# A change to a kernel

A Trainium2 kernel in raw Bass. Each change is traced through the code before it is run; then its result is given, and at the end why.

## The inputs

From the reference program:

~~~python
kernel_name = 'mk_gnn_preln_d1_gnn_r8_b2c915'
_drawn_inputs = setup_inputs
def setup_inputs(seed: int=0):
    np.random.seed(seed)
    _w = jnp.asarray
    def _rec_inputs():
        import jax
        import jax.numpy as jnp
        _gk = jax.random.key(seed)
        x = -0.000202 + 1 * jax.random.normal(jax.random.fold_in(_gk, 1), (6250, 128), jnp.float32)
        src = jax.random.randint(jax.random.fold_in(_gk, 2), (100000,), 0, 6250, jnp.int32)
        dst = jax.random.randint(jax.random.fold_in(_gk, 3), (100000,), 0, 6250, jnp.int32)
        _o = jnp.argsort(dst, stable=True)
        src = src[_o]
        dst = dst[_o]
        edge_attr_128 = 9.41057e-06 + 1 * jax.random.normal(jax.random.fold_in(_gk, 11), (100000, 128), jnp.float32)
        return (x, src, dst, edge_attr_128)
    x, src, dst, edge_attr_128 = _rec_inputs()
    def _L0_gnn_setup():
        import jax, jax.numpy as jnp
        import numpy as np
        ALPHA = 0.2
        N_NODES = 6250
        N_EDGES = 200000
        IN_F = 128
        OUT_F = 128
        key = jax.random.key(seed)
        k1, k2, k3, k4, k5 = jax.random.split(key, 5)
        x = jax.random.normal(k1, (N_NODES, IN_F), dtype=jnp.float32)
        edge = jax.random.randint(k2, (2, N_EDGES), 0, N_NODES, dtype=jnp.int64)
        edge_embed = jax.random.normal(k3, (N_EDGES, OUT_F), dtype=jnp.float32)
        a = jax.random.normal(k4, (OUT_F, IN_F + OUT_F), dtype=jnp.float32) * (1.414 * np.sqrt(2.0 / (OUT_F + IN_F + OUT_F)))
        a_2 = jax.random.normal(k5, (1, OUT_F), dtype=jnp.float32) * (1.414 * np.sqrt(2.0 / (1 + OUT_F)))
        return {'x': x, 'edge': edge, 'edge_embed': edge_embed, 'a': a, 'a_2': a_2}
    _L0_gnn_all = _L0_gnn_setup()
    _L0_gnn_in = {k: v for k, v in _L0_gnn_all.items() if k in ('a', 'a_2')}
    del _L0_gnn_all
    return {'x': x, 'src': src, 'dst': dst, 'edge_attr_128': edge_attr_128, 'L0_gnn_a': _L0_gnn_in['a'], 'L0_gnn_a_2': _L0_gnn_in['a_2']}
def setup_inputs(seed=0):
    import zlib
    import numpy as np
    out = dict(_drawn_inputs(seed))
    spreads = {}
    factors = {}
    for name, (base, spread) in spreads.items():
        noise = np.random.default_rng([zlib.crc32(name.encode()), seed]).standard_normal(out[name].shape)
        drawn = base * np.exp(spread * noise) if base else spread * noise
        out[name] = jnp.asarray(drawn.astype(out[name].dtype))
    for name, factor in factors.items():
        out[name] = (out[name] * factor).astype(out[name].dtype)
    return out
~~~

## The kernel

This version passes the check below. Parts that the changes do not touch are left out, as marked.

~~~python
from contextlib import ExitStack
import numpy as np
import concourse.bass as bass
from concourse import mybir
ALU = mybir.AluOpType
ACT = mybir.ActivationFunctionType
F32 = mybir.dt.float32
BF16 = mybir.dt.bfloat16
I16 = mybir.dt.int16
I32 = mybir.dt.int32
U32 = mybir.dt.uint32
AX_X = mybir.AxisListType.X
ENGINE = mybir.EngineType
P = 128
NODES, EDGES, FEAT = 6250, 100000, 128
EPS = 1e-5
SLOPE = 0.2
TINY = 1e-12
WINDOWS = -(-NODES // P)
BUCKETS = WINDOWS + 1
LAST_ROWS = NODES - (WINDOWS - 1) * P
COLS = EDGES // P
TAIL = EDGES - COLS * P
GT = 8
RG = 7
RT = GT * RG
ROUNDS = -(-(COLS + 1) // RT)
TILES = ROUNDS * RT
GROUPS = ROUNDS * RG
LAST_FULL = COLS - (GROUPS - 1) * GT
CHUNKS = [2, 4, 4, 2, 2]
assert sum(CHUNKS) == ROUNDS and RT >= BUCKETS - 1
FIRST = [sum(CHUNKS[:c]) for c in range(len(CHUNKS))]
STEP_ROUND = [FIRST[c] + c for c in range(len(CHUNKS))]
STEP_ROUNDS = ROUNDS + len(CHUNKS)
STEPS = STEP_ROUNDS * RG
MAXT = max(CHUNKS) * RT
SLOTS = 2 * RG
ROW = FEAT + 4
PROB, SRC = FEAT, FEAT + 1
SPAN = 9
ACT_PAIRS = 4
BB = 10
ADD_LAG = 2
PER_BANK = 3
NO_CHECK = "the table's entries are clamped on chip"
FETCH = 5
AHEAD = 4
BLOCKS = -(-TILES // P)
PLAN = [
    ("count", 0), ("stats",), ("rank", 0), ("nodes",), ("feed", 0, 1), ("feed", 1, 1), ("feed", 2, 12),
    ("count", 1), ("rank", 1), ("feed", 14, 12), ("count", 2), ("feed", 26, 4), ("rank", 2),
    ("feed", 30, 5), ("count", 3), ("rank", 3), ("feed", 35, 7), ("count", 4), ("rank", 4), ("feed", 42, 4),
    ("pairs", 0, 0, 3, 46, 4), ("pairs", 1, 0, 5, 58, 4), ("pairs", 2, 0, 5, 78, 4),
    ("pairs", 3, 0, 3, 98, 0), ("pairs", 4, 0, 3, 98, 0),
]
def stretches(c, r0, r1):
    cuts = {r0, r1} | {r for r in (CHUNKS[c] - 1, CHUNKS[c]) if r0 < r < r1}
    if c == 0 and r0 == 0:
        cuts.add(1)
    cuts = sorted(cuts)
    return list(zip(cuts, cuts[1:]))
def run_feeds(engine, g0, n, feed_group):
    if n == 1:
        feed_group(g0)
    else:
        with engine.Fori(g0, g0 + n) as g:
            feed_group(g)
def run_pairs(engine, c, r0, r1, g0, per, step, feed_group):
    after = {(j + 1) * RG // per - 1: j for j in range(per)}
    for lo, hi in stretches(c, r0, r1):
        def body(r):
            for k in range(RG):
                step(c, r, k)
                if k in after:
                    feed_group(g0 - per * r0 + per * r + after[k])
        if hi - lo == 1:
            body(lo)
        else:
            with engine.Fori(lo, hi) as r:
                body(r)
def early(c):
    return 0 < c < len(CHUNKS) - 1
def hot_buffer(k):
    return 2 if k == RG - 1 else k % 2
def gnn_kernel(nc, x, src, edge_attr, a, a_2, out):
    ctx = ExitStack()
    with ctx:
        def sb(name, shape, dt):
            return ctx.enter_context(nc.sbuf_tensor(name, shape, dt))
        def sem(name):
            return ctx.enter_context(nc.semaphore(name))
        ordered = nc.dram_tensor("ordered_rows", [TILES * P, ROW], F32, kind="Internal").ap()
        self_part = nc.dram_tensor("self_part", [P, WINDOWS * ROW], F32, kind="Internal").ap()
        places = nc.dram_tensor("places", [TILES, P], BF16, kind="Internal").ap()
        feed = sb("feed", [P, SLOTS * GT * ROW], F32)
        back = sb("back", [P, SLOTS * GT * ROW], F32)
        acc = sb("acc", [P, (BUCKETS + SPAN - 1) * ROW], F32)
# ... lines 99 to 109 left out
        src16 = sb("src16", [P, TILES], I16)
        bucket = sb("bucket", [P, TILES], BF16)
        dest = sb("dest", [P, SLOTS * GT], U32)
        junk = sb("junk", [P, GT, P], F32)
# ... lines 114 to 118 left out
        below = sb("below", [P, P], BF16)
        above = sb("above", [P, P], BF16)
        ones_bf = sb("ones_bf", [P, P], BF16)
        zeros = sb("zeros", [1, PER_BANK * (FEAT + 1)], BF16)
        lane = sb("lane", [P, 1], F32)
        bucket_no = sb("bucket_no", [P, BUCKETS], F32)
        ends = sb("ends", [P, BUCKETS + 1], BF16)
        shift = sb("shift", [P, BUCKETS], F32)
        first_pair = sb("first_pair", [BUCKETS, 2], F32)
        first_pair_i = sb("first_pair_i", [BUCKETS, 1], I32)
        edge_score = sb("edge_score", [P, GT], F32)
        node_part = sb("node_part", [P, GT], F32)
        zed = sb("zed", [P, GT], F32)
# ... lines 132 to 134 left out
        rstd = sb("rstd", [P, WINDOWS], F32)
        denom = sb("denom", [P, WINDOWS], F32)
        inv = sb("inv", [P, WINDOWS], F32)
        kept = sb("kept", [P, WINDOWS], F32)
        pair_no = sb("pair_no", [P, MAXT + RT], I16)
        psum_set = sb("psum_set", [65, MAXT + RT + GT], I16)
        half = back[:, :].bitcast(BF16)
        hot = half[:, 0:BUCKETS * MAXT]
        count = half[:, BUCKETS * MAXT:2 * BUCKETS * MAXT]
# ... lines 144 to 154 left out
        placeT = hots[:, 20:24, :].bitcast(BF16).rearrange("p c f -> p (c f)")[:, 0:BLOCKS * P]
        stats = feed[:, (SLOTS * GT - 3) * ROW:(SLOTS * GT - 3) * ROW + 6 * WINDOWS]
        psum = ctx.enter_context(nc.psum_tensor("psum", [P, 8 * 512], F32))
        psum_sets = psum[:, 0:6 * 512].rearrange("p (s b f) -> p s b f", s=2, b=3)
        SCORES, RANKS = 6, 7
        def bank(b, lo, n, rows=P):
            return psum[0:rows, b * 512 + lo:b * 512 + lo + n]
        names = """x_loaded a_loaded src_loaded pool_set released landed fed vec hots_done ends_done shift_done picks_done picks_added
            started_done pairs_done table_done place_made placeT_done placeT_copied place_stored
            weights_step weights_copied stats_done mean_done var_done std_done rstd_done centred_done
            centredT_done centredT_copied self_done self_copied self_saved parts_done acc_zero
            edge_dots place_hot_done window_copied selected zed_done node_scores leaky_done prob_done tagged act_hot dve_hot dist_done
            step_done acc_done scaled_done scaledT_done scaledT_copied out_ready self_added result_done
            final_loaded stored""".split()
        (x_loaded, a_loaded, src_loaded, pool_set, released, landed, fed, vec, hots_done, ends_done, shift_done, picks_done, picks_added,
         started_done, pairs_done, table_done, place_made, placeT_done, placeT_copied, place_stored,
         weights_step, weights_copied, stats_done, mean_done, var_done, std_done, rstd_done, centred_done,
         centredT_done, centredT_copied, self_done, self_copied, self_saved, parts_done, acc_zero,
         edge_dots, place_hot_done, window_copied, selected, zed_done, node_scores, leaky_done, prob_done, tagged, act_hot, dve_hot, dist_done,
         step_done, acc_done, scaled_done, scaledT_done, scaledT_copied, out_ready, self_added, result_done,
         final_loaded, stored) = (sem(n) for n in names)
        load_sem = [sem(f"load{k}") for k in range(RG)]
        place_sem = [sem(f"place{k}") for k in range(RG)]
        scattered = [sem(f"scattered{k}") for k in range(RG)]
        back_sem = [sem(f"back{k}") for k in range(RG)]
        feed_g = feed[:, :].rearrange("p (g r) -> p g r", r=GT * ROW)
        back_g = back[:, :].rearrange("p (g r) -> p g r", r=GT * ROW)
        edge_cols = edge_attr[0:COLS * P, :].rearrange("(p t) f -> p t f", t=COLS)
        ordered_g = ordered.rearrange("(g p u) r -> g p (u r)", p=P, u=GT)
        acc_w = acc[:, :].rearrange("p (w r) -> p w r", r=ROW)
        fin_x = feed[:, WINDOWS * ROW:2 * WINDOWS * ROW].rearrange("p (w r) -> p w r", r=ROW)
        stage = hots[:, 0:RG, :]
        stageT = hots[:, RG:2 * RG, :]
        def x_windows(dst):
            whole = x[0:(WINDOWS - 1) * P, :].rearrange("(w p) f -> p w f", p=P)
            return ((dst[:, 0:WINDOWS - 1, 0:FEAT], whole),
                    (dst[0:LAST_ROWS, WINDOWS - 1, 0:FEAT], x[(WINDOWS - 1) * P:NODES, :]))
        HOT, PRODUCT, ADD = 0, 32, 64
        LAST_WIN, LAST_SLOT = (BUCKETS - 1) * ROW, (SLOTS * GT - 1) * ROW
        MOST = {HOT: (LAST_WIN, LAST_SLOT), PRODUCT: (LAST_SLOT, 5 * 512 + (PER_BANK - 1) * (FEAT + 1)),
                ADD: (LAST_WIN, LAST_SLOT)}
        def load_pairs(engine, S, what, lo, n):
            got = []
            for at in range(2 * lo, 2 * (lo + n), 10):
                _, vals = nc.values_load_multi_w_load_instructions(
                    table[what:what + 1, bass.ds(S * (2 * GT) + at, min(10, 2 * (lo + n) - at))], engines=[engine],
                    min_val=0, max_val=max(MOST[what]), skip_runtime_bounds_check_because=NO_CHECK)
                got += vals
            first, second = (
                [nc.s_assert_within(v, 0, most, skip_runtime_bounds_check_because=NO_CHECK) for v in got[e::2]]
                for e, most in enumerate(MOST[what]))
            return first, second
        def step_no(c, r, k):
            return (STEP_ROUND[c] + r) * RG + k
        def row_tags(slot):
            return feed_g[:, bass.ds(slot, 1), :].rearrange("p g (u r) -> p (g u) r", r=ROW)
        block = ctx.enter_context(nc.Block())
        @block.sync
        def _(sp):
            def load(g, slot, k):
                sp.dma_start(row_tags(slot)[:, :, 0:FEAT], edge_cols[:, bass.ds(g * GT, GT), :])\
                  .then_inc(load_sem[k], 16)
            def load_places(g, k):
                rows = places[bass.ds(g * GT, GT), :].rearrange("(a t) p -> a (t p)", a=1)
                sp.dma_start(place_rows[:, k, :], rows.to_broadcast([P, GT * P])).then_inc(place_sem[k], 16)
            sp.dma_start(src_row[:, 0:COLS], src[0:COLS * P].rearrange("(p t) -> p t", t=COLS)).then_inc(src_loaded, 16)
            sp.wait_ge(pool_set, 1)
# ... lines 222 to 236 left out
            def pass_on(r, k, first, last=False):
                g = r * RG + k
                sp.wait_ge(load_sem[k], 16 * (r + 1))
                sp.wait_ge(place_sem[k], 16 * (r + 1))
                sp.sem_inc(landed, 1)
                if last and k + AHEAD >= RG:
                    return
                if not first or k + AHEAD >= RG:
                    sp.wait_ge(leaky_done, g + AHEAD - RG + 1)
                load_places(g + AHEAD, (k + AHEAD) % RG)
# ... lines 247 to 272 left out
            sp.wait_ge(self_saved, 16)
            sp.dma_start(feed[:, 0:WINDOWS * ROW], self_part).then_inc(final_loaded, 16)
            for dst, part in x_windows(fin_x):
                sp.dma_start(dst, part).then_inc(final_loaded, 16)
            out_w = out[0:(WINDOWS - 1) * P, :].rearrange("(w p) f -> p w f", p=P)
            for i in range(WINDOWS // RG):
                sp.wait_ge(result_done, RG * (i + 1))
                n = RG if i < WINDOWS // RG - 1 else RG - 1
                sp.dma_start(out_w[:, RG * i:RG * i + n, :], fin_x[:, RG * i:RG * i + n, 0:FEAT]).then_inc(stored, 16)
# ... lines 282 to 284 left out
        def _(pool):
            pool.memset(src_row[:, COLS:TILES], WINDOWS * P).then_inc(pool_set, 1)
            pool.memset(acc_w[:, :, FEAT:ROW], 0.0).then_inc(pool_set, 1)
            pool.memset(acc_w[:, WINDOWS - 1, 0:FEAT], 0.0).then_inc(pool_set, 1)
            pool.iota(bucket_no[:, :], [[1, BUCKETS]], base=0, channel_multiplier=0,
                      allow_small_or_imprecise_dtypes=True).then_inc(pool_set, 1)
            pool.iota(lane[:, :], [[1, 1]], base=0, channel_multiplier=1,
                      allow_small_or_imprecise_dtypes=True).then_inc(pool_set, 1)
            pool.memset(below[:, :], 1.0).then_inc(pool_set, 1)
            pool.memset(above[:, :], 1.0).then_inc(pool_set, 1)
            pool.memset(ident[:, :], 0.0).then_inc(pool_set, 1)
            pool.memset(ident_bf[:, :], 0.0).then_inc(pool_set, 1)
            pool.memset(ones_bf[:, :], 1.0).then_inc(pool_set, 1)
            pool.memset(ones_row, 1.0).then_inc(pool_set, 1)
            pool.memset(ends[:, :], 0.0).then_inc(pool_set, 1)
            pool.memset(eps_col[:, :], EPS).then_inc(pool_set, 1)
            pool.memset(score_parts[:, :, :], 0.0).then_inc(pool_set, 1)
            pool.memset(zeros[:, :], 0.0).then_inc(pool_set, 1)
            pool.wait_ge(pool_set, 15)
            pool.affine_select(out=below[:, :], in_=below[:, :], compare_op=ALU.is_gt, fill=0.0, base=0,
                               pattern=[[1, P]], channel_multiplier=-1).then_inc(pool_set, 1)
            pool.affine_select(out=above[:, :], in_=above[:, :], compare_op=ALU.is_gt, fill=0.0, base=0,
                               pattern=[[-1, P]], channel_multiplier=1).then_inc(pool_set, 1)
            for m in (ident, ident_bf):
                pool.affine_select(out=m[:, :], in_=m[:, :], compare_op=ALU.not_equal, fill=1.0, base=0,
                                   pattern=[[-1, P]], channel_multiplier=1).then_inc(pool_set, 1)
            pool.iota(pair_no[:, :], [[1, MAXT + RT]], base=0, channel_multiplier=0,
                      allow_small_or_imprecise_dtypes=True).then_inc(pool_set, 1)
            pool.iota(psum_set[:, 0:(MAXT + RT) // (2 * GT) * 2 * GT], [[0, (MAXT + RT) // (2 * GT)], [3 * 512, 2], [0, GT]],
                      base=0, channel_multiplier=0, allow_small_or_imprecise_dtypes=True).then_inc(pool_set, 1)
            pool.iota(psum_set[:, (MAXT + RT) // (2 * GT) * 2 * GT:], [[3 * 512, (GT + (MAXT + RT) % (2 * GT)) // GT], [0, GT]],
                      base=0, channel_multiplier=0, allow_small_or_imprecise_dtypes=True).then_inc(pool_set, 1)
            tags = feed[:, :].rearrange("p (n r) -> p n r", r=ROW)
            pool.memset(tags[:, :, FEAT:ROW], 0.0).then_inc(pool_set, 1)
            pool.iota(node_id[:, :], [[P, BUCKETS], [1, ROW]], base=0, channel_multiplier=0,
                      allow_small_or_imprecise_dtypes=True).then_inc(pool_set, 1)
            def scatter_round(r, parity):
                for k in range(RG):
                    slot = parity * RG + k
                    pool.wait_ge(fed, r * RG + k + 1)
                    if not isinstance(r, int) or r > 0:
                        pool.wait_ge(scattered[k], r * (16 * GT))
                    pool.sem_inc(released, 1)
                    for u in range(GT):
                        n = slot * GT + u
                        pool.indirect_dma_start(
                            out=ordered, out_offset=bass.IndirectOffsetOnAxis(ap=dest[:, n:n + 1], axis=0),
                            in_=feed[:, n * ROW:(n + 1) * ROW], in_offset=None,
                        ).then_inc(scattered[k], 16)
            scatter_round(0, 0)
            scatter_round(1, 1)
            with pool.Fori(1, ROUNDS // 2) as i:
                scatter_round(2 * i, 0)
                scatter_round(2 * i + 1, 1)
        @block.scalar
        def _(act):
# ... lines 341 to 353 left out
            def nodes():
# ... lines 355 to 357 left out
                with act.Fori(0, WINDOWS // RG) as i:
# ... lines 359 to 366 left out
                    for k in range(RG):
                        w = RG * i + k
                        act.wait_ge(self_done, w + 1)
                        act.activation(acc[:, bass.ds(w * ROW, FEAT + 1)], bank(k, P, FEAT + 1), ACT.Copy,
                                       scale=rstd[:, bass.ds(w, 1)]).then_inc(self_copied, 1)
                act.wait_ge(self_copied, WINDOWS)
                act.dma_start(self_part, acc[:, 0:WINDOWS * ROW]).then_inc(self_saved, 16)
            def scale_rows(g):
                tags = row_tags(g % SLOTS)
                act.wait_ge(leaky_done, g + 1)
                act.activation(tags[:, :, PROB], leaky[:, bass.ds(g % 2, 1), :].rearrange("p a t -> p (a t)"),
                               ACT.Exp, scale=-1.0).then_inc(prob_done, 1)
                act.activation(tags[:, :, SRC], src16[:, bass.ds(g * GT, GT)], ACT.Copy).then_inc(tagged, 1)
                act.activation(dest[:, bass.ds((g % SLOTS) * GT, GT)], src_row[:, bass.ds(g * GT, GT)], ACT.Copy)
                act.wait_ge(prob_done, g + 1)
                for u in range(GT):
                    emb = tags[:, u, 0:FEAT]
                    last = act.activation(emb, emb, ACT.Copy, scale=tags[:, u, PROB:PROB + 1])
                last.then_inc(fed, 1)
            def feed_group(g):
                if not isinstance(g, int) or g > 0:
                    scale_rows(g - 1)
                if isinstance(g, int) and g == GROUPS - 1:
                    scale_rows(g)
            def read_back(c, r, k):
                g = (FIRST[c] + r) * RG + k
                act.dma_start(back_g[:, bass.ds(((FIRST[c] + r) % 2) * RG + k, 1), :],
                              ordered_g[bass.ds(g, 1), :, :].rearrange("g p r -> p g r")).then_inc(back_sem[k], 16)
            def scattered_chunk(c):
                for q in range(RG):
                    act.wait_ge(scattered[q], 16 * GT * (FIRST[c] + CHUNKS[c]))
            def start_chunk(c):
                if early(c):
                    return
                if c == 0:
                    act.wait_ge(table_done, len(CHUNKS))
                    act.wait_ge(pool_set, 24)
                else:
                    act.wait_ge(step_done, STEP_ROUND[c] * RG)
                scattered_chunk(c)
                for q in range(FETCH):
                    read_back(c, 0, q)
            def step(c, r, k):
                S, n = step_no(c, r, k), CHUNKS[c]
                wins, slots = load_pairs(ENGINE.Activation, S, HOT, 0, ACT_PAIRS)
                later = not isinstance(S, int) or S >= 2
                if later:
                    act.wait_ge(step_done, S - 1)
                if isinstance(r, int) and r == n and c + 1 < len(CHUNKS) and early(c + 1) and 1 <= k <= FETCH:
                    if k == 1:
                        scattered_chunk(c + 1)
# ... lines 418 to 429 left out
                for u in range(ACT_PAIRS):
                    act.activation(hots[:, hot_buffer(k) * GT + u, :], dist[:, u, :], ACT.Relu, bias=1.0,
                                   scale=-1.0).then_inc(act_hot, 1)
            for what, *at in PLAN:
                if what == "stats":
                    nodes()
                elif what == "feed":
                    run_feeds(act, *at, feed_group)
                elif what == "pairs":
                    if at[1] == 0:
                        start_chunk(at[0])
                    run_pairs(act, *at, step, feed_group)
            with act.Fori(0, WINDOWS // RG) as i:
                for k in range(RG):
                    act.wait_ge(scaledT_done, RG * i + k + 1)
                    act.copy(stageT[:, k, :], bank(k, 0, P)).then_inc(scaledT_copied, 1)
        @block.tensor
        def _(pe):
            pe.wait_ge(pool_set, 19)
            pe.wait_ge(place_made, 1)
            for b in range(BLOCKS):
                n = min(P, TILES - b * P)
                pe.matmul(bank(b, 0, P, n), place_bf[:, b * P:b * P + n], ident_bf[:, :], start=True, stop=True)\
                  .then_inc(placeT_done, 1)
            pe.wait_ge(a_loaded, 32)
            pe.wait_ge(placeT_copied, BLOCKS)
            pe.transpose(bank(SCORES, 128, P), a_sb[:, 0:FEAT], ident[:, :])
            pe.transpose(bank(SCORES, 256, P), a_sb[:, FEAT:2 * FEAT], ident[:, :])
            pe.matmul(bank(SCORES, 384, P), a2_row, ones_row, start=True, stop=True).then_inc(weights_step, 1)
            pe.wait_ge(weights_copied, 3)
            pe.matmul(bank(SCORES, 0, 1), a_sb[:, 0:FEAT], a2_wide[:, 0:1], start=True, stop=True)
            pe.matmul(bank(SCORES, P, P), a2_wide, a_sb[:, FEAT:2 * FEAT], start=True, stop=True)\
              .then_inc(weights_step, 1)
            def rank_sums(c):
                pe.wait_ge(ends_done, c + 1)
                pe.matmul(bank(RANKS, 0, BUCKETS), below[:, :], ends[:, 1:BUCKETS + 1], start=True, stop=False)
                pe.matmul(bank(RANKS, 0, BUCKETS), above[:, :], ends[:, 0:BUCKETS], start=False, stop=True)
                pe.matmul(bank(RANKS, 64, 1, BUCKETS), ends[:, 0:BUCKETS], ones_bf[:, 0:1], start=True, stop=True)\
                  .then_inc(shift_done, 1)
            def pick_sums(c, i):
                tiles = CHUNKS[c] * RT
                first = isinstance(i, int) and i == 0
                for k in range(BB):
                    pe.wait_ge(picks_done, c * BUCKETS + i * BB + k + 1)
                    pe.matmul(bank(RANKS, P, tiles), ident[:, :], picked[:, k * tiles:(k + 1) * tiles],
                              start=first and k == 0, stop=k == BB - 1, skip_group_check=True)\
                      .then_inc(picks_added, 1)
            def table_sums(c):
                npairs = CHUNKS[c] * RT + RT
                pe.wait_ge(started_done, c + 1)
                pe.matmul(bank(RANKS, P, npairs, 65), ones_bf[0:BUCKETS, 0:65], started[:, 0:npairs],
                          start=True, stop=True).then_inc(pairs_done, 1)
            def products(i):
                for k in range(RG):
                    pe.wait_ge(centred_done, RG * i + k + 1)
                    pe.transpose(bank(k, 0, P), stage[:, k, :], ident[:, :]).then_inc(centredT_done, 1)
                for k in range(RG):
                    pe.wait_ge(centredT_copied, RG * i + k + 1)
                    pe.matmul(bank(k, P, FEAT + 1), stageT[:, k, :], A1w[:, :], start=True, stop=True)\
                      .then_inc(self_done, 1)
            def look_up(g):
                pe.wait_ge(place_hot_done, g + 1)
                for u in range(GT):
                    for part in range(3):
                        last = pe.matmul(bank(SCORES, u * BUCKETS, BUCKETS), place_hot[:, u * P:(u + 1) * P],
                                         score_parts[:, part, :], start=part == 0, stop=part == 2)
                last.then_inc(node_scores, 1)
            def feed_group(g):
                if not isinstance(g, int) or g < GROUPS - 1:
                    look_up(g + 1)
            def step(c, r, k):
                S = step_no(c, r, k)
                slots, outs = load_pairs(ENGINE.PE, S, PRODUCT, 0, GT)
                if not isinstance(S, int) or S >= 2:
                    pe.wait_ge(acc_done, S - 1)
                for b in range(3):
                    pe.matmul(psum_sets[:, bass.ds(S % 2, 1), b, 0:PER_BANK * (FEAT + 1)], zeros[:, 0:P], zeros[:, :],
                              start=True, stop=False, skip_group_check=True)
                for u in range(GT):
# ... lines 509 to 512 left out
                    last = pe.matmul(psum[:, bass.ds(outs[u], FEAT + 1)], hots[:, hot_buffer(k) * GT + u, :],
                                     back[:, bass.ds(slots[u], FEAT + 1)], start=False, stop=u == GT - 1,
                                     skip_group_check=True)
                last.then_inc(step_done, 1)
            for what, *at in PLAN:
                if what == "count":
                    rank_sums(at[0])
                elif what == "rank" and at[0] == 0:
# ... lines 521 to 527 left out
                    with pe.Fori(BUCKETS // BB, WINDOWS // RG) as i:
                        products(i)
                elif what == "rank":
                    pick_sums(at[0], 0)
                    with pe.Fori(1, BUCKETS // BB) as i:
                        pick_sums(at[0], i)
                    table_sums(at[0])
                elif what == "nodes":
                    look_up(0)
                elif what == "feed":
                    run_feeds(pe, *at, feed_group)
                elif what == "pairs":
                    run_pairs(pe, *at, step, feed_group)
            pe.wait_ge(acc_done, STEPS)
            with pe.Fori(0, WINDOWS // RG) as i:
                for k in range(RG):
                    pe.wait_ge(scaled_done, RG * i + k + 1)
                    pe.transpose(bank(k, 0, P), stage[:, k, :], ident[:, :]).then_inc(scaledT_done, 1)
                for k in range(RG):
                    pe.wait_ge(scaledT_copied, RG * i + k + 1)
                    pe.matmul(bank(k, P, P), stageT[:, k, :], A2T[:, :], start=True, stop=True).then_inc(out_ready, 1)
        @block.vector
        def _(dve):
            made = [0]
            def done(ins):
                made[0] += 1
                ins.then_inc(vec, 1)
                dve.wait_ge(vec, made[0])
            dve.wait_ge(src_loaded, 32)
            dve.wait_ge(pool_set, 20)
            dve.tensor_copy(src16[:, :], src_row[:, :]).then_inc(vec, 1)
            tmp = picked[:, 0:TILES].bitcast(I32)
            dve.tensor_scalar(tmp, src_row[:, :], 7, None, ALU.arith_shift_right).then_inc(vec, 1)
            dve.wait_ge(vec, 2)
            made[0] = 2
            done(dve.tensor_copy(bucket[:, :], tmp))
            done(dve.tensor_scalar(tmp, src_row[:, :], P - 1, None, ALU.bitwise_and))
            dve.tensor_copy(place_bf, tmp).then_inc(place_made, 1)
            dve.wait_ge(place_made, 1)
            def count_chunk(c):
                t0, tiles = FIRST[c] * RT, CHUNKS[c] * RT
                with dve.Fori(0, BUCKETS // BB) as i:
                    for k in range(BB):
                        dve.tensor_scalar(hot[:, bass.ds((i * BB + k) * tiles, tiles)], bucket[:, t0:t0 + tiles],
                                          bucket_no[:, bass.ds(i * BB + k, 1)], None, ALU.is_equal)\
                           .then_inc(hots_done, 1)
                dve.wait_ge(hots_done, BUCKETS * (c + 1))
                flat = BUCKETS * tiles
                done(dve.tensor_tensor_scan(count[:, 0:flat], hot[:, 0:flat], hot[:, 0:flat], 0.0, ALU.add, ALU.max))
                by_bucket = count[:, 0:flat].rearrange("p (b t) -> p b t", t=tiles)
                dve.tensor_copy(ends[:, 1:BUCKETS + 1], by_bucket[:, :, tiles - 1]).then_inc(ends_done, 1)
            def rank_chunk(c):
                t0, tiles = FIRST[c] * RT, CHUNKS[c] * RT
                dve.wait_ge(shift_done, c + 1)
                done(dve.tensor_scalar(shift[:, :], bank(RANKS, 0, BUCKETS), -1.0, None, ALU.add))
                def pick(i, k, first):
                    at = bass.ds((i * BB + k) * tiles, tiles)
                    n = c * BUCKETS + i * BB + k
                    if not first:
                        dve.wait_ge(picks_added, n - BB + 1)
                    dve.scalar_tensor_tensor(out=picked[:, k * tiles:(k + 1) * tiles], in0=count[:, at],
                                             scalar=shift[:, bass.ds(i * BB + k, 1)], in1=hot[:, at],
                                             op0=ALU.add, op1=ALU.mult).then_inc(picks_done, 1)
                for k in range(BB):
                    pick(0, k, c == 0)
# ... lines 593 to 633 left out
                row = float(ROW)
                dve.tensor_scalar(pairs[HOT:HOT + 1, :, 0], win[HOT:HOT + 1], row, None, ALU.mult).then_inc(vec, 1)
                dve.tensor_scalar(pairs[HOT:HOT + 1, :, 1], tile[HOT:HOT + 1], row, None, ALU.mult).then_inc(vec, 1)
                dve.tensor_scalar(pairs[PRODUCT:PRODUCT + 1, :, 0], tile[PRODUCT:PRODUCT + 1], row, None, ALU.mult)\
                   .then_inc(vec, 1)
                dve.tensor_scalar(adds[:, :, 0], steps[ADD:ADD + 1, :, 0], row, None, ALU.mult).then_inc(vec, 1)
                dve.tensor_scalar(own[:, :, taken, 0], steps[ADD:ADD + 1, :, ACT_PAIRS:], row, None, ALU.mult)\
                   .then_inc(vec, 1)
                dve.tensor_scalar(own[:, :, taken, 1], since[ADD:ADD + 1, :, ACT_PAIRS:], row, None, ALU.mult)\
                   .then_inc(vec, 1)
                made[0] += 6
                dve.wait_ge(vec, made[0])
                dve.wait_ge(pool_set, 22)
                done(dve.tensor_tensor(since, steps, steps[:, :, 0:1].to_broadcast([65, npairs // GT, GT]), ALU.subtract))
                done(dve.tensor_scalar(adds[:, :, 1], since[ADD:ADD + 1, :, GT - 1], row, None, ALU.mult))
                wide = FEAT + 1
                done(dve.tensor_scalar(wrap, tile, float(PER_BANK), float(512 - PER_BANK * wide), ALU.is_ge, ALU.mult))
                done(dve.tensor_scalar(win, tile, float(2 * PER_BANK), float(512 - PER_BANK * wide), ALU.is_ge, ALU.mult))
                done(dve.tensor_tensor(wrap, wrap, win, ALU.add))
                done(dve.tensor_tensor(wrap, wrap, psum_set[:, (s0 % 2) * GT:(s0 % 2) * GT + npairs], ALU.add))
                done(dve.scalar_tensor_tensor(out=wrap, in0=tile, scalar=float(wide), in1=wrap, op0=ALU.mult, op1=ALU.add))
                dve.tensor_copy(pairs[PRODUCT:PRODUCT + 1, :, 1], wrap[PRODUCT:PRODUCT + 1]).then_inc(table_done, 1)
                dve.wait_ge(table_done, c + 1)
            def node_stats():
                dve.wait_ge(x_loaded, 32)
                dve.wait_ge(pool_set, 23)
                for w in range(WINDOWS):
                    dve.bn_stats(stats[:, w * 6:(w + 1) * 6], acc[:, w * ROW:w * ROW + FEAT]).then_inc(stats_done, 1)
                dve.wait_ge(stats_done, WINDOWS)
                both = stats.rearrange("p (w s) -> p w s", s=6)
                mean, var, half_gap = moments[:, :, 0], moments[:, :, 1], kept[:, :]
                dve.tensor_tensor(mean, both[:, :, 1], both[:, :, 4], ALU.add).then_inc(vec, 1)
                dve.tensor_tensor(half_gap, both[:, :, 1], both[:, :, 4], ALU.subtract).then_inc(vec, 1)
                dve.tensor_tensor(var, both[:, :, 2], both[:, :, 5], ALU.add).then_inc(vec, 1)
                made[0] += 3
                dve.wait_ge(vec, made[0])
                done(dve.tensor_scalar(mean, mean, -0.5, None, ALU.mult))
                done(dve.tensor_scalar(half_gap, half_gap, 0.5, None, ALU.mult))
                done(dve.tensor_tensor(half_gap, half_gap, half_gap, ALU.mult))
                dve.scalar_tensor_tensor(out=var, in0=var, scalar=1.0 / FEAT, in1=half_gap, op0=ALU.mult,
                                         op1=ALU.add).then_inc(var_done, 1)
                dve.wait_ge(std_done, 1)
                dve.reciprocal(rstd[:, :], rstd[:, :]).then_inc(rstd_done, 1)
            def nodes():
                dve.wait_ge(self_copied, WINDOWS)
                full, rest = acc_w[:, 0:WINDOWS, FEAT], score_rest[:, 0:WINDOWS]
                done(dve.tensor_copy(score_parts[:, 0, 0:WINDOWS], full))
                done(dve.tensor_tensor(rest, full, score_parts[:, 0, 0:WINDOWS], ALU.subtract))
                done(dve.tensor_copy(score_parts[:, 1, 0:WINDOWS], rest))
                done(dve.tensor_tensor(rest, rest, score_parts[:, 1, 0:WINDOWS], ALU.subtract))
                dve.tensor_copy(score_parts[:, 2, 0:WINDOWS], rest).then_inc(parts_done, 1)
                dve.wait_ge(parts_done, 1)
                dve.wait_ge(weights_copied, 5)
                start_group(0)
            def start_group(g):
                slot = g % SLOTS
                dve.wait_ge(landed, g + 1)
                dve.tensor_scalar(place_hot[:, :], place_rows[:, bass.ds(g % RG, 1), :].rearrange("p a n -> p (a n)"),
                                  lane[:, :], None, ALU.is_equal).then_inc(place_hot_done, 1)
                dve.tensor_copy(window[:, :], bucket[:, bass.ds(g * GT, GT)]).then_inc(window_copied, 1)
                for u in range(GT):
                    dve.scalar_tensor_tensor(out=junk[:, u, :],
                                             in0=feed[:, bass.ds((slot * GT + u) * ROW, FEAT)],
                                             scalar=1.0, in1=edge_w[:, :], op0=ALU.mult, op1=ALU.mult,
                                             accum_out=edge_score[:, u:u + 1]).then_inc(edge_dots, 1)
            def end_group(g):
# ... lines 700 to 713 left out
                dve.scalar_tensor_tensor(out=leaky[:, bass.ds(g % 2, 1), :].rearrange("p a t -> p (a t)"),
                                         in0=zed[:, :], scalar=SLOPE, in1=zed[:, :],
                                         op0=ALU.mult, op1=ALU.max).then_inc(leaky_done, 1)
            def feed_group(g):
                end_group(g)
                if not isinstance(g, int) or g < GROUPS - 1:
                    start_group(g + 1)
            def add_step(S, first_win, others):
# ... lines 722 to 725 left out
                def wait():
                    dve.wait_ge(step_done, S + 1)
                    if not isinstance(S, int) or S > 0:
                        dve.wait_ge(acc_done, S)
                with dve.If(others >= PER_BANK * ROW):
                    wait()
                    dve.tensor_tensor(sums[:, 1:], sums[:, 1:], new[:, 1:], ALU.add)
                wait()
                dve.tensor_tensor(sums[:, 0], sums[:, 0], new[:, 0], ALU.add).then_inc(acc_done, 1)
            def step(c, r, k):
                S = step_no(c, r, k)
                lag = not isinstance(S, int) or S >= ADD_LAG
                if isinstance(S, int) and S == 0:
                    dve.wait_ge(self_saved, 16)
                    dve.memset(acc[:, :], 0.0).then_inc(acc_zero, 1)
                    dve.wait_ge(acc_zero, 1)
                    dve.wait_ge(pool_set, 24)
                skip = 0 if lag else 1
                wins, slots = load_pairs(ENGINE.DVE, S, ADD, skip, 1 + GT - ACT_PAIRS - skip)
                if lag:
                    add_step(S - ADD_LAG, wins.pop(0), slots.pop(0))
                if not isinstance(r, int) or r < CHUNKS[c]:
                    dve.wait_ge(back_sem[k], 16 * (FIRST[c] + r + 1))
                for u in range(ACT_PAIRS, GT):
                    dve.tensor_scalar(hots[:, hot_buffer(k) * GT + u, :], node_id[:, bass.ds(wins[u - ACT_PAIRS], P)],
                                      back[:, bass.ds(slots[u - ACT_PAIRS] + SRC, 1)], None, ALU.is_equal)\
                       .then_inc(dve_hot, 1)
            for what, *at in PLAN:
                if what == "count":
                    count_chunk(at[0])
                elif what == "rank":
# ... lines 757 to 759 left out
                elif what == "nodes":
                    nodes()
                elif what == "feed":
                    run_feeds(dve, *at, feed_group)
                elif what == "pairs":
                    run_pairs(dve, *at, step, feed_group)
            for S in range(STEPS - ADD_LAG, STEPS):
                (first,), (others,) = load_pairs(ENGINE.DVE, S + ADD_LAG, ADD, 0, 1)
                add_step(S, first, others)
            dve.wait_ge(acc_done, STEPS)
            total = acc_w[:, 0:WINDOWS, PROB]
            done(dve.tensor_scalar(denom[:, :], total, 0.0, TINY, ALU.is_equal, ALU.mult))
            done(dve.tensor_tensor(denom[:, :], denom[:, :], total, ALU.add))
            done(dve.reciprocal(inv[:, :], denom[:, :]))
            done(dve.tensor_tensor(kept[:, :], total, inv[:, :], ALU.mult))
            dve.wait_ge(final_loaded, 48)
            with dve.Fori(0, WINDOWS // RG) as i:
                for k in range(RG):
                    w = RG * i + k
                    dve.tensor_scalar(stage[:, k, :], acc[:, bass.ds(w * ROW, FEAT)], inv[:, bass.ds(w, 1)], None,
                                      ALU.mult).then_inc(scaled_done, 1)
                for k in range(RG):
                    w = RG * i + k
                    xw = feed[:, bass.ds((WINDOWS + w) * ROW, FEAT)]
                    dve.scalar_tensor_tensor(out=xw, in0=feed[:, bass.ds(w * ROW, FEAT)],
                                             scalar=kept[:, bass.ds(w, 1)], in1=xw, op0=ALU.mult,
                                             op1=ALU.add).then_inc(self_added, 1)
                for k in range(RG):
                    w = RG * i + k
                    xw = feed[:, bass.ds((WINDOWS + w) * ROW, FEAT)]
                    dve.wait_ge(out_ready, w + 1)
                    dve.wait_ge(self_added, w + 1)
                    dve.tensor_tensor(xw, xw, bank(k, P, P), ALU.add).then_inc(result_done, 1)
_INS = [("x", F32), ("src", I32), ("edge_attr_128", F32), ("L0_gnn_a", F32), ("L0_gnn_a_2", F32)]
def kernel(x, src, dst, edge_attr_128, L0_gnn_a, L0_gnn_a_2):
# ... lines 795 to 799 left out
    for name, dt in _INS:
        arr = np.ascontiguousarray(given[name])
        arrays[f"in_{name}"] = arr
        args.append(nc.dram_tensor(f"in_{name}", arr.shape, dt, kind="ExternalInput").ap())
    args.append(nc.dram_tensor("out_0", (NODES, FEAT), F32, kind="ExternalOutput").ap())
# ... lines 805 to 808 left out
~~~

## The check

Each version is built for the chip and then run in the instruction-level simulator with its race detector on. The run must end, and the outputs must be finite and agree with the reference within bounds. A version can fail by a data race, a semaphore race, a deadlock, NaN or inf, wrong values, a read of memory that it has not written, or a refusal by the build. The simulator fills memory that was never written with NaN and refuses most reads of bytes that still belong to an earlier tile. The race detector takes semaphore waits and drains, with what follows from them, as order. Queue order serves between TensorE's matmuls and transposes, except in the row-tile case below; on another engine it does not order a compute instruction's write after an earlier compute instruction's read, whatever the distance. It also counts as data races, when nothing orders them, two engines on one PSUM bank and 32-partition quadrant, reads included; two matmuls from different row tiles of one tiling mode into one bank and quadrant; and two Pool instructions in which different Q7 cores both read or both write the same 16 partitions, the cores being counted from each operand's start partition. A wait on an engine's compute instruction covers its earlier compute instructions. Most reads of SBUF or PSUM bytes last written under another tensor's name are refused, padding included.

## Change 1, to the kernel above

~~~diff
--- before.py
+++ after.py
@@ -50,9 +50,9 @@
 PLAN = [
     ("count", 0), ("stats",), ("rank", 0), ("nodes",), ("feed", 0, 1), ("feed", 1, 1), ("feed", 2, 12),
     ("count", 1), ("rank", 1), ("feed", 14, 12), ("count", 2), ("feed", 26, 4), ("rank", 2),
-    ("feed", 30, 5), ("count", 3), ("rank", 3), ("feed", 35, 7), ("count", 4), ("rank", 4), ("feed", 42, 4),
-    ("pairs", 0, 0, 3, 46, 4), ("pairs", 1, 0, 5, 58, 4), ("pairs", 2, 0, 5, 78, 4),
-    ("pairs", 3, 0, 3, 98, 0), ("pairs", 4, 0, 3, 98, 0),
+    ("feed", 30, 5), ("count", 3), ("rank", 3), ("feed", 35, 7), ("count", 4), ("rank", 4), ("feed", 42, 5),
+    ("pairs", 0, 0, 3, 47, 4), ("pairs", 1, 0, 5, 59, 3), ("pairs", 2, 0, 5, 74, 4),
+    ("pairs", 3, 0, 1, 94, 3), ("pairs", 3, 1, 2, 97, 1), ("pairs", 3, 2, 3, 98, 0), ("pairs", 4, 0, 3, 98, 0),
 ]
 def stretches(c, r0, r1):
     cuts = {r0, r1} | {r for r in (CHUNKS[c] - 1, CHUNKS[c]) if r0 < r < r1}
@@ -122,6 +122,7 @@
         zeros = sb("zeros", [1, PER_BANK * (FEAT + 1)], BF16)
         lane = sb("lane", [P, 1], F32)
         bucket_no = sb("bucket_no", [P, BUCKETS], F32)
+        bucket_no_bf = sb("bucket_no_bf", [P, BUCKETS], BF16)
         ends = sb("ends", [P, BUCKETS + 1], BF16)
         shift = sb("shift", [P, BUCKETS], F32)
         first_pair = sb("first_pair", [BUCKETS, 2], F32)
@@ -164,14 +165,14 @@
             weights_step weights_copied stats_done mean_done var_done std_done rstd_done centred_done
             centredT_done centredT_copied self_done self_copied self_saved parts_done acc_zero
             edge_dots place_hot_done window_copied selected zed_done node_scores leaky_done prob_done tagged act_hot dve_hot dist_done
-            step_done acc_done scaled_done scaledT_done scaledT_copied out_ready self_added result_done
+            step_done acc_done inv_done scaled_done scaledT_done scaledT_copied out_ready self_added result_done
             final_loaded stored""".split()
         (x_loaded, a_loaded, src_loaded, pool_set, released, landed, fed, vec, hots_done, ends_done, shift_done, picks_done, picks_added,
          started_done, pairs_done, table_done, place_made, placeT_done, placeT_copied, place_stored,
          weights_step, weights_copied, stats_done, mean_done, var_done, std_done, rstd_done, centred_done,
          centredT_done, centredT_copied, self_done, self_copied, self_saved, parts_done, acc_zero,
          edge_dots, place_hot_done, window_copied, selected, zed_done, node_scores, leaky_done, prob_done, tagged, act_hot, dve_hot, dist_done,
-         step_done, acc_done, scaled_done, scaledT_done, scaledT_copied, out_ready, self_added, result_done,
+         step_done, acc_done, inv_done, scaled_done, scaledT_done, scaledT_copied, out_ready, self_added, result_done,
          final_loaded, stored) = (sem(n) for n in names)
         load_sem = [sem(f"load{k}") for k in range(RG)]
         place_sem = [sem(f"place{k}") for k in range(RG)]
@@ -288,6 +289,8 @@
             pool.memset(acc_w[:, WINDOWS - 1, 0:FEAT], 0.0).then_inc(pool_set, 1)
             pool.iota(bucket_no[:, :], [[1, BUCKETS]], base=0, channel_multiplier=0,
                       allow_small_or_imprecise_dtypes=True).then_inc(pool_set, 1)
+            pool.iota(bucket_no_bf[:, :], [[1, BUCKETS]], base=0, channel_multiplier=0,
+                      allow_small_or_imprecise_dtypes=True).then_inc(pool_set, 1)
             pool.iota(lane[:, :], [[1, 1]], base=0, channel_multiplier=1,
                       allow_small_or_imprecise_dtypes=True).then_inc(pool_set, 1)
             pool.memset(below[:, :], 1.0).then_inc(pool_set, 1)
@@ -300,7 +303,7 @@
             pool.memset(eps_col[:, :], EPS).then_inc(pool_set, 1)
             pool.memset(score_parts[:, :, :], 0.0).then_inc(pool_set, 1)
             pool.memset(zeros[:, :], 0.0).then_inc(pool_set, 1)
-            pool.wait_ge(pool_set, 15)
+            pool.wait_ge(pool_set, 16)
             pool.affine_select(out=below[:, :], in_=below[:, :], compare_op=ALU.is_gt, fill=0.0, base=0,
                                pattern=[[1, P]], channel_multiplier=-1).then_inc(pool_set, 1)
             pool.affine_select(out=above[:, :], in_=above[:, :], compare_op=ALU.is_gt, fill=0.0, base=0,
@@ -400,7 +403,7 @@
                     return
                 if c == 0:
                     act.wait_ge(table_done, len(CHUNKS))
-                    act.wait_ge(pool_set, 24)
+                    act.wait_ge(pool_set, 25)
                 else:
                     act.wait_ge(step_done, STEP_ROUND[c] * RG)
                 scattered_chunk(c)
@@ -439,13 +442,18 @@
                     if at[1] == 0:
                         start_chunk(at[0])
                     run_pairs(act, *at, step, feed_group)
+            act.wait_ge(inv_done, 1)
             with act.Fori(0, WINDOWS // RG) as i:
+                for k in range(RG):
+                    w = RG * i + k
+                    act.activation(stage[:, k, :], acc[:, bass.ds(w * ROW, FEAT)], ACT.Copy,
+                                   scale=inv[:, bass.ds(w, 1)]).then_inc(scaled_done, 1)
                 for k in range(RG):
                     act.wait_ge(scaledT_done, RG * i + k + 1)
                     act.copy(stageT[:, k, :], bank(k, 0, P)).then_inc(scaledT_copied, 1)
         @block.tensor
         def _(pe):
-            pe.wait_ge(pool_set, 19)
+            pe.wait_ge(pool_set, 20)
             pe.wait_ge(place_made, 1)
             for b in range(BLOCKS):
                 n = min(P, TILES - b * P)
@@ -554,7 +562,7 @@
                 ins.then_inc(vec, 1)
                 dve.wait_ge(vec, made[0])
             dve.wait_ge(src_loaded, 32)
-            dve.wait_ge(pool_set, 20)
+            dve.wait_ge(pool_set, 21)
             dve.tensor_copy(src16[:, :], src_row[:, :]).then_inc(vec, 1)
             tmp = picked[:, 0:TILES].bitcast(I32)
             dve.tensor_scalar(tmp, src_row[:, :], 7, None, ALU.arith_shift_right).then_inc(vec, 1)
@@ -566,13 +574,13 @@
             dve.wait_ge(place_made, 1)
             def count_chunk(c):
                 t0, tiles = FIRST[c] * RT, CHUNKS[c] * RT
-                with dve.Fori(0, BUCKETS // BB) as i:
-                    for k in range(BB):
-                        dve.tensor_scalar(hot[:, bass.ds((i * BB + k) * tiles, tiles)], bucket[:, t0:t0 + tiles],
-                                          bucket_no[:, bass.ds(i * BB + k, 1)], None, ALU.is_equal)\
-                           .then_inc(hots_done, 1)
-                dve.wait_ge(hots_done, BUCKETS * (c + 1))
                 flat = BUCKETS * tiles
+                shape = [P, BUCKETS, tiles]
+                dve.tensor_tensor(hot[:, 0:flat].rearrange("p (b t) -> p b t", t=tiles),
+                                  bucket[:, t0:t0 + tiles].rearrange("p (a t) -> p a t", a=1).to_broadcast(shape),
+                                  bucket_no_bf[:, :].rearrange("p (b a) -> p b a", a=1).to_broadcast(shape),
+                                  ALU.is_equal).then_inc(hots_done, 1)
+                dve.wait_ge(hots_done, c + 1)
                 done(dve.tensor_tensor_scan(count[:, 0:flat], hot[:, 0:flat], hot[:, 0:flat], 0.0, ALU.add, ALU.max))
                 by_bucket = count[:, 0:flat].rearrange("p (b t) -> p b t", t=tiles)
                 dve.tensor_copy(ends[:, 1:BUCKETS + 1], by_bucket[:, :, tiles - 1]).then_inc(ends_done, 1)
@@ -643,7 +651,7 @@
                    .then_inc(vec, 1)
                 made[0] += 6
                 dve.wait_ge(vec, made[0])
-                dve.wait_ge(pool_set, 22)
+                dve.wait_ge(pool_set, 23)
                 done(dve.tensor_tensor(since, steps, steps[:, :, 0:1].to_broadcast([65, npairs // GT, GT]), ALU.subtract))
                 done(dve.tensor_scalar(adds[:, :, 1], since[ADD:ADD + 1, :, GT - 1], row, None, ALU.mult))
                 wide = FEAT + 1
@@ -656,7 +664,7 @@
                 dve.wait_ge(table_done, c + 1)
             def node_stats():
                 dve.wait_ge(x_loaded, 32)
-                dve.wait_ge(pool_set, 23)
+                dve.wait_ge(pool_set, 24)
                 for w in range(WINDOWS):
                     dve.bn_stats(stats[:, w * 6:(w + 1) * 6], acc[:, w * ROW:w * ROW + FEAT]).then_inc(stats_done, 1)
                 dve.wait_ge(stats_done, WINDOWS)
@@ -739,7 +747,7 @@
                     dve.wait_ge(self_saved, 16)
                     dve.memset(acc[:, :], 0.0).then_inc(acc_zero, 1)
                     dve.wait_ge(acc_zero, 1)
-                    dve.wait_ge(pool_set, 24)
+                    dve.wait_ge(pool_set, 25)
                 skip = 0 if lag else 1
                 wins, slots = load_pairs(ENGINE.DVE, S, ADD, skip, 1 + GT - ACT_PAIRS - skip)
                 if lag:
@@ -770,14 +778,11 @@
             total = acc_w[:, 0:WINDOWS, PROB]
             done(dve.tensor_scalar(denom[:, :], total, 0.0, TINY, ALU.is_equal, ALU.mult))
             done(dve.tensor_tensor(denom[:, :], denom[:, :], total, ALU.add))
-            done(dve.reciprocal(inv[:, :], denom[:, :]))
+            dve.reciprocal(inv[:, :], denom[:, :]).then_inc(inv_done, 1)
+            dve.wait_ge(inv_done, 1)
             done(dve.tensor_tensor(kept[:, :], total, inv[:, :], ALU.mult))
             dve.wait_ge(final_loaded, 48)
             with dve.Fori(0, WINDOWS // RG) as i:
-                for k in range(RG):
-                    w = RG * i + k
-                    dve.tensor_scalar(stage[:, k, :], acc[:, bass.ds(w * ROW, FEAT)], inv[:, bass.ds(w, 1)], None,
-                                      ALU.mult).then_inc(scaled_done, 1)
                 for k in range(RG):
                     w = RG * i + k
                     xw = feed[:, bass.ds((WINDOWS + w) * ROW, FEAT)]
~~~

### Trace

**Step 1. The diff, hunk by hunk.**
- PLAN: groups move between feed and pairs entries; chunk 3 splits into rounds 0, 1, 2 with per = 3, 1, 0.
- New SBUF `bucket_no_bf` [128, 50] bf16.
- New semaphore `inv_done`, in both name lists.
- Pool: one more iota; own wait 15 → 16.
- Act `start_chunk`: `pool_set` 24 → 25.
- Act tail: waits `inv_done`, writes `stage` from `acc` and `inv`, increments `scaled_done`.
- PE: `pool_set` 19 → 20.
- DVE: `pool_set` 20 → 21, 22 → 23, 23 → 24, 24 → 25.
- `count_chunk`: 50 `tensor_scalar` become one broadcast `tensor_tensor`; `hots_done` counts c + 1.
- DVE tail: the reciprocal increments `inv_done`; the seven `stage` writes leave.

**Step 2. Does PLAN still cover each group once?** COLS = 781, RT = 56, ROUNDS = 14, GROUPS = 98. Feeds reach 46. Pairs 0: 47 + 3·4 gives 47..58. Pairs 1: 5·3 gives 59..73. Pairs 2: 5·4 gives 74..93. Pairs 3: round 0 gives 94..96, and round 1 has g0 − 1 + 1 + 0 = 97. With per = 3, `after` is {1:0, 3:1, 6:2}; with per = 1 it is {6:0}. `stretches(3, 1, 2)` yields one pair, so r is an int and `g == GROUPS - 1` fires `scale_rows(97)`. Coverage is complete.

**Step 3. Does a chunk start wait for rows not yet fed?** Chunks 1, 2, 3 are early.
- Chunk 1 at (0, 2, 1) needs 6 rounds, 42 groups; `feed_group(46)` has long run.
- Chunk 2 at (1, 4, 1) needs 10 rounds, 70 groups. Rounds 0..3 of pairs 1 ran groups 59..70, and `feed_group(70)` calls `scale_rows(69)`, which brings `fed` to 70. That is exactly enough.
- Chunk 3 at (2, 4, 1) needs 84; `feed_group(90)` brought `fed` to 90.
- Chunk 4 needs 98, reached in chunk 3 round 1. `start_chunk(3)` runs once, because only one entry has `at[1] == 0`, and returns early.

No deadlock shows here. Part of Act's `step` and of SP's loops is left out and unchanged.

**Step 4. Pool counts.** The first group is src_row 1, acc tags 2, acc last window 3, bucket_no 4, bucket_no_bf 5, lane 6, below 7, above 8, ident 9, ident_bf 10, ones_bf 11, ones_row 12, ends 13, eps 14, score_parts 15, zeros 16. Then the affine selects make 17..20, pair_no 21, psum_set 22 and 23, feed tags 24, node_id 25. PE's 20 covers the identities, DVE's 21 pair_no, 23 psum_set, 24 the tags, 25 node_id. SP's 1 is still src_row. The start of Act's block is left out, so a pool wait there cannot be judged.

**Step 5. Is the new comparison legal and ordered?** The iota writes 0..49, exact in bf16, under the name `bucket_no_bf`; it is the fifth increment, before DVE passes 21. The operands are [128, 50 (step 0), tiles] and [128, 50, tiles (step 0)], all bf16 in SBUF from partition 0, and the flat result has index b·tiles + t, the same layout as before. The largest is 50·224 = 11200 elements, inside the `hot` half. For the write over `hot` after the earlier picks read it, `dve.wait_ge(table_done, c + 1)` ends each rank and covers the picks. `hots_done` takes one increment per chunk and is waited at c + 1 before the scan. This closes. The extra 100 bytes are small; left-out declarations prevent a total.

**Step 6. Act's new reads and writes at the tail.** `act.wait_ge(inv_done, 1)` follows `dve.wait_ge(acc_done, STEPS)` in DVE's stream, so `acc` and `inv` are complete. Each `add_step` waited `step_done`, so PE's reads of `hots` are over before `stage` is written. In trip i + 1, Act overwrites `stage[:, k, :]` after waiting `scaledT_done` up to RG·i + RG, so the transposes of trip i have read it. `stageT` is rewritten only after the trip i + 1 transposes, which follow the trip i matmuls on PE. The SBUF side closes.

**Step 7. What else did the removed block order?** PE's tail writes `bank(k, 0, P)` after `scaled_done`, then `bank(k, P, P)` after `scaledT_copied`. DVE reads `bank(k, P, P)` in `dve.tensor_tensor(xw, xw, bank(k, P, P), ALU.add)`.

Before the change, the `scaled_done` increments of trip i + 1 came from DVE instructions behind the trip i result adds. A wait on a DVE compute instruction covers the earlier ones, so PE's wait for 8 at trip 1 also covered the adds on banks 0..6.

After the change, trip 0 by hand: Act raises `scaled_done` to 7; PE transposes into banks 0..6 and raises `scaledT_done` to 7; Act copies them out; PE multiplies into columns 128..255 and raises `out_ready` to 7. DVE may then begin the seven adds.

Trip 1: Act has already passed `scaledT_done` 7 and needs nothing more to raise `scaled_done` to 8..14. PE waits `scaled_done` 8 and transposes into bank 0, columns 0..127. DVE's trip 0 add on bank 0 waits only `out_ready` 1 and `self_added` 1. Nothing from that add reaches PE or Act.

**Step 8. Could another wait restore that edge?** `result_done` is waited only by SP's store loop. PE's remaining wait in its last loop is `scaledT_copied`, fed by Act, whose tail waits are `scaledT_done` and the single `inv_done`. The `Fori` loops are written separately per engine, each carrying no printed wait on DVE. PE's order within itself says nothing about DVE. So trip 1's transpose, and its matmul over the very columns being added, are both unordered with trip 0's read. The same holds for trips 2..6, and in the middle trip 3, bank 4 is rewritten for window 25 while window 18 may be unread.

**Step 9. What it means on the chip.** The PSUM page of the Trainium skill says that a TensorE write and a VectorE read in one bank and quadrant must be guarded by semaphore, even at different columns, and that a collision is an error. The transpose in columns 0..127 therefore conflicts with the read of 128..255, and the matmul conflicts on the same bytes. DVE also has the `self_added` work in front of its adds, so PE can run ahead of it.

**Step 10. Weighing.** The plan, pool counts, comparison and SBUF accesses close. The one fault is the missing order between DVE's result reads of trip i and PE's bank writes of trip i + 1, a consequence of moving `scaled_done` to Act. It is present on every schedule as a missing edge; stale or overwritten sums would be a secondary effect. The forecast is a data race on PSUM banks 0..6 in the final loop.

Verdict before the run: it fails with a data race (chance of passing: 4 in 100).

### Result

The version failed with a data race.

~~~text
PsumBankConflict: PSUM bank conflict (core 0): PE WRITE(psum) and the earlier DVE READ(psum) both use PSUM bank 0, partitions 0-31, and nothing orders them: the earlier instruction is DVE instruction #3141 and engine PE is only synchronized with DVE instructions through #3132.
Prior Instruction I-39395 : DVE TensorTensor wait:S[self_added]>=R[DVE_tmp_39276] out=[dt.float32@feed_set:R[DVE_tmp_39254][[14784, 128], [1, 128]]] in=[dt.float32@feed_set:R[DVE_tmp_39254][[14784, 128], [1, 128]], dt.float32@psum_set+128:[[4096, 128], [1, 128]]] op=AluOpType.add  update:S[result_done]++1
Current Instruction I-25636 :  PE Matmult wait:S[scaled_done]>=R[PE_tmp_25633] out=[dt.float32@psum_set:[[4096, 128], [1, 128]]] in=[dt.float32@ident_set:[[128, 128], [1, 128]], dt.float32@hots_set:[[3072, 128], [1, 128]]] start_tensor_calc=True stop_tensor_calc=True is_transpose=True tile_size=(128, 128) tile_position=(0, 0)  update:S[scaledT_done]++1
~~~

## Trying a fix

Steps 7 and 8 found this. PE's trip 1 transpose into bank 0 meets the trip 0 result add, DVE #3141. #3132 fits the reciprocal behind `inv_done`: `kept` and seven `self_added` instructions come between. PE must wait for `result_done` of the previous trip.

~~~diff
--- before.py
+++ after.py
@@ -549,4 +549,5 @@
             pe.wait_ge(acc_done, STEPS)
             with pe.Fori(0, WINDOWS // RG) as i:
+                pe.wait_ge(result_done, RG * i)
                 for k in range(RG):
                     pe.wait_ge(scaled_done, RG * i + k + 1)
~~~

At trip i, `RG * i` counts every result add of the earlier trips, so both PE writes and Act's copy follow them on banks 0 to 6. Trip 0 waits for 0. No cycle arises: those adds need only `out_ready` from matmuls already issued and DVE's own work. SP's waits still hold, since `result_done` only rises. A fault hidden in left-out lines is the remaining risk, and it looks small. Chance of passing: 93 in 100.

The patched version passed the check.

The run confirms that the missing wait on DVE's adds was the fault; the patched version was not run on a chip. It cures the race and keeps the whole change. Bank 0's transpose now waits for all seven earlier adds where its own bank's would do, which gives up that overlap. Act could wait on `result_done` before its scaling instead. The forecast's "need only" overlooks `dve.wait_ge(final_loaded, 48)`, behind SP's loads.

## Why change 1 failed

The deciding rule is in the check and in the Trainium skill's PSUM page: two engines on one bank and quadrant need a semaphore between them, even at other columns. Before the change, `scaled_done` came from DVE instructions queued behind the previous trip's adds, and a wait on an engine's compute instruction covers its earlier compute instructions. A chip would be exposed to a collision error and wrong reads, and the later matmul overwrites the bytes being added (not run).

The trace in hindsight. The forecast was right, by the right cause. Step 7 decided it, by listing the order that left with the removed `scaled_done` block; step 8 found no other edge. Both hold, and the result settles that no unseen line restores the edge. The patched version adds one wait in PE's last loop, so the plan, the pool counts and the broadcast comparison passed the check together with it. Step 3 partly rested on left-out lines of Act's `step` and SP's loops, step 4 on the unseen start of Act's block, and step 8 on SP's stores, printed only in part.

To carry over. When a producer moves to another engine but keeps its semaphore, list which earlier reads and writes by the old engine that semaphore also ordered, above all PSUM reads before a bank is reused in the next loop trip, and check that each that still needs the order gets it, directly or through other waits.
